# A change to a kernel

A Trainium2 kernel in raw Bass. Each change is traced through the code before it is run; then its result is given, and at the end why.

## The inputs

From the reference program:

~~~python
kernel_name = 'mk_seq_postln_d1_jaxref_r8_70a1f8'
_drawn_inputs = setup_inputs
def setup_inputs(seed: int=0):
    np.random.seed(seed)
    _w = jnp.asarray
    def _L0_attn_setup():
        import jax, jax.numpy as jnp
        import numpy as np
        LN_EPS = 1e-05
        key = jax.random.key(seed)
        ks = jax.random.split(key, 5)
        B, S, E, H = (4, 128, 128, 16)
        sd = E ** (-0.5)
        return {'x': jax.random.normal(ks[0], (B, S, E), jnp.float32), 'Wq': jax.random.normal(ks[1], (E, E), jnp.float32) * sd, 'Wk': jax.random.normal(ks[2], (E, E), jnp.float32) * sd, 'Wv': jax.random.normal(ks[3], (E, E), jnp.float32) * sd, 'bias_table': jax.random.normal(ks[4], (2 * S - 1, H), jnp.float32) * 0.02, 'ln_gamma': jnp.ones((E,), jnp.float32), 'ln_beta': jnp.zeros((E,), jnp.float32)}
    _L0_attn_in = _L0_attn_setup()
    def _L0_ffn_setup():
        import jax, jax.numpy as jnp
        import numpy as np
        B, T, D, FF, E, TOP_K = (8, 256, 128, 512, 8, 2)
        key = jax.random.key(seed)
        kx, kr, k1, k2 = jax.random.split(key, 4)
        x = jax.random.normal(kx, (B, T, D), dtype=jnp.float32)
        Wr = jax.random.normal(kr, (E, D), dtype=jnp.float32) * 0.02
        W1 = jax.random.normal(k1, (E, D, FF), dtype=jnp.float32) * 0.02
        W2 = jax.random.normal(k2, (E, FF, D), dtype=jnp.float32) * 0.02
        return {'x': x, 'Wr': Wr, 'W1': W1, 'W2': W2}
    _L0_ffn_in = _L0_ffn_setup()
    _d = {'L0_attn_x': _L0_attn_in['x'], 'L0_attn_Wq': _L0_attn_in['Wq'], 'L0_attn_Wk': _L0_attn_in['Wk'], 'L0_attn_Wv': _L0_attn_in['Wv'], 'L0_attn_bias_table': _L0_attn_in['bias_table'], 'L0_attn_ln_gamma': _L0_attn_in['ln_gamma'], 'L0_attn_ln_beta': _L0_attn_in['ln_beta'], 'L0_ffn_Wr': _L0_ffn_in['Wr'], 'L0_ffn_W1': _L0_ffn_in['W1'], 'L0_ffn_W2': _L0_ffn_in['W2']}
    _x0 = _d['L0_attn_x']
    _d['L0_attn_x'] = jax.random.normal(jax.random.fold_in(jax.random.key(seed), 1), (2, 1024, 128), dtype=_x0.dtype)
    del _x0
    return _d
def setup_inputs(seed=0):
    import zlib
    import numpy as np
    out = dict(_drawn_inputs(seed))
    spreads = {'L0_attn_ln_gamma': (1.0, 0.2), 'L0_attn_ln_beta': (0.0, 0.1)}
    factors = {}
    for name, (base, spread) in spreads.items():
        noise = np.random.default_rng([zlib.crc32(name.encode()), seed]).standard_normal(out[name].shape)
        drawn = base * np.exp(spread * noise) if base else spread * noise
        out[name] = jnp.asarray(drawn.astype(out[name].dtype))
    for name, factor in factors.items():
        out[name] = (out[name] * factor).astype(out[name].dtype)
    return out
~~~

## The kernel

This version passes the check below. Parts that the changes do not touch are left out, as marked.

~~~python
from contextlib import ExitStack
import numpy as np
import concourse.bass as bass
from concourse import mybir
F32 = mybir.dt.float32
BF16 = mybir.dt.bfloat16
I32 = mybir.dt.int32
U32 = mybir.dt.uint32
ALU = mybir.AluOpType
ACT = mybir.ActivationFunctionType
AX_X = mybir.AxisListType.X
P = 128
B, S, E = 2, 1024, 128
H = 16
D = E // H
N = B * S
NT = N // P
TABLE = 255
SCALE = float(E) ** -0.5
LN_EPS = 1e-5
NE, FF = 8, 512
CHUNK = 2 * N // NE
FC = FF // P
Q_PARTS = [0, 0, 0, 1, 1, 2]
K_PARTS = [0, 1, 2, 0, 1, 0]
ROWS = D * len(Q_PARTS)
MROWS = 3
HROWS = 64
KROWS = ROWS + MROWS
PAIRS = H // 2
HALF = 512
GH = 4
NG = H // GH
KC = S // P
UNITS = B * (S // HALF) * NG
GROUP = 3
TILES = [(c, hh) for c in range(KC) for hh in range(GH)]
GROUPS = [TILES[i:i + GROUP] for i in range(0, len(TILES), GROUP)]
GPU = len(GROUPS)
RING = 4
ITER_UNITS = NG
ITERS = UNITS // ITER_UNITS
GPI = GPU * ITER_UNITS
ST = HALF // P
VW = 32
ROWF = E + 1
UNIT_DMAS = 5
ROUTE_UNIT = 1
ZROWS = 4
V_ITER = 15
CONST_STEPS = 22
SAFE = 36.0
def build(nc, x_rows, x_t, w_qkv_t, bias_toeplitz, bias_last, gamma, beta, wr_t, w1, w2, out):
    ctx = ExitStack()
    with ctx:
        def sb(name, shape, dt=F32):
            return ctx.enter_context(nc.sbuf_tensor(name, shape, dt))
        def psum(name, shape, dt=F32):
            return ctx.enter_context(nc.psum_tensor(name, shape, dt))
        def sem(name):
            return ctx.enter_context(nc.semaphore(name))
        q_op = nc.dram_tensor("q_op", (B, PAIRS, 2, KROWS, S), BF16, kind="Internal").ap()
        k_op = nc.dram_tensor("k_op", (B, PAIRS, 2, KROWS, S), BF16, kind="Internal").ap()
        by_rank = nc.dram_tensor("by_rank", (NE * N, ROWF), F32, kind="Internal").ap()
        by_slot = nc.dram_tensor("by_slot", (2 * N, E), F32, kind="Internal").ap()
# ... lines 66 to 69 left out
        is_safe = sb("is_safe", [1, 1], I32)
        row_max = sb("row_max", [P, GH * KC])
        neg_max = sb("neg_max", [GH * KC, 2, P])
        max_part = sb("max_part", [GH * KC, MROWS, P], BF16)
        xt_sb = sb("xt_sb", [P, N])
        wqkv_sb = sb("wqkv_sb", [P, 3 * E])
        part = [sb(f"part{j}", [P, 2, N], BF16) for j in range(3)]
        resid = sb("resid", [P, 2, HALF])
        v_aug = sb("v_aug", [P, B * KC, H * VW])
        toep = sb("toep", [P, H, 2 * P])
        last_bc = sb("last_bc", [P, E])
        gamma_bc = sb("gamma_bc", [P, E])
        beta_bc = sb("beta_bc", [P, E])
        xb = sb("xb", [P, NT, E])
        wr_sb = sb("wr_sb", [P, NE])
        wr_c = sb("wr_c", [P, NE])
        ident = sb("ident", [P, P])
        ones = sb("ones", [P, P])
        tri = sb("tri", [P, P], BF16)
        ones_bf = sb("ones_bf", [P, P], BF16)
        pad_rows = sb("pad_rows", [B * PAIRS * 2, 2, HALF], BF16)
        zero_fill = sb("zero_fill", [P, ZROWS * ROWF])
        vsum = sb("vsum", [P, B, 3, E])
        ubase = sb("ubase", [P, B, 3, E])
        corr_t = sb("corr_t", [P, B * NG, 2 * P])
        bias_out = sb("bias_out", [P, NT, E])
        q_g = [sb(f"q_g{i}", [P, 2, HALF], BF16) for i in range(2)]
        k_g = [sb(f"k_g{i}", [P, 2, S], BF16) for i in range(2)]
        v_g = [sb(f"v_g{i}", [P, KC, GH * VW]) for i in range(2)]
        probs = sb("probs", [P, RING, GROUP, HALF])
        out_t = [sb(f"out_t{i}", [P, HALF]) for i in range(2)]
# ... lines 101 to 152 left out
        bank = [psum(f"bank{i}", [P, HALF]) for i in range(2)]
# ... lines 154 to 159 left out
        part1_ready = sem("part1_ready")
        resid_ready = sem("resid_ready")
        part2_ready = sem("part2_ready")
        part3_ready = sem("part3_ready")
# ... lines 164 to 177 left out
        v_copied = sem("v_copied")
        vsum_ready = sem("vsum_ready")
        base_ready = sem("base_ready")
        corr_ready = sem("corr_ready")
        corr_copied = sem("corr_copied")
# ... lines 183 to 193 left out
        v_step = sem("v_step")
# ... lines 195 to 232 left out
        SETUP_SLOTS = [scores[i // 3][:, i % 3, :] for i in range(6)] + [bank[0][:], bank[1][:]]
        def settle(engine):
            engine.sem_inc(settled, 1)
        def piece(j, i):
            b, t, th = i // 4, i % 2, i // 2 % 2
            return part[j][:, t, b * S + th * HALF:b * S + (th + 1) * HALF]
        def store_part(engine, b, j):
            for t, op, parts in ((0, q_op, Q_PARTS), (1, k_op, K_PARTS)):
                for i in range(len(parts)):
                    if parts[i] == j:
                        engine.dma_start(op[b, :, :, i * D:(i + 1) * D, :].rearrange("p a d s -> (p a) d s"),
                                         part[j][:, t, b * S:(b + 1) * S]).then_inc(parts_stored[b], 16)
        block = ctx.enter_context(nc.Block())
        @block.sync
        def _(sp):
# ... lines 248 to 251 left out
            sp.dma_start(toep[:], bias_toeplitz).then_inc(aux_loaded[0], 16)
            sp.dma_start(last_bc[:], bias_last.broadcast_to([P, E])).then_inc(aux_loaded[4], 16)
            for j, ready in enumerate((part1_ready, part2_ready, part3_ready)):
                sp.wait_ge(ready, 4)
# ... lines 256 to 261 left out
            with sp.Fori(0, B) as b:
                sp.wait_ge(batch_stored, b + 1)
                settle(sp)
                with sp.Fori(0, S // HALF) as half:
                    for g in range(NG):
                        i = g % 2
                        sp.wait_ge(unit_done, sp.snap(b * (NG * S // HALF) + half * NG + g + 1))
                        qs = bass.ds(half * HALF, HALF)
                        for a in range(2):
# ... lines 271 to 273 left out
                            sp.dma_start(q_g[i][rows, :, :], q_op[bass.ds(b, 1), 2 * g:2 * g + 2, a, :, qs]
                                         .rearrange("o p r s -> r (o p) s")).then_inc(operands_loaded[i], 16)
                        sp.dma_start(v_g[i][:], v_aug[:, bass.ds(b * KC, KC), g * GH * VW:(g + 1) * GH * VW]
                                     ).then_inc(operands_loaded[i], 16)
            with sp.Fori(0, NE // 2) as c2:
# ... lines 279 to 299 left out
        def _(pool):
            steps = [0]
            def step(ins):
                steps[0] += 1
                ins.then_inc(const_step, 1)
# ... lines 305 to 307 left out
            for i, op in enumerate((q_op, k_op)):
                pool.dma_start(op.rearrange("b p a r s -> (b p a) r s")[:, ROWS:KROWS, :]
                               .rearrange("x r (h s) -> x (r h) s", s=HALF),
                               pad_rows[:, i:i + 1, :].broadcast_to([B * PAIRS * 2, MROWS * S // HALF, HALF])
                               ).then_inc(pads_stored, 16)
            step(nc.gpsimd.memset(ones[:], 1.0))
            step(nc.gpsimd.memset(ident[:], 0.0))
            step(nc.gpsimd.memset(ones_bf[:], 1.0))
# ... lines 316 to 324 left out
            va = v_aug[:].rearrange("p c (h w) -> p c h w", w=VW)
            step(nc.gpsimd.memset(va[:, 0:KC, :, D:VW], 0.0))
            step(nc.gpsimd.memset(va[:, KC:, :, D:VW], 0.0))
            pool.wait_ge(const_step, 14)
            step(nc.gpsimd.memset(va[:, :, :, D:D + 1], 1.0))
            step(nc.gpsimd.memset(expo[:], -0.5))
            step(nc.gpsimd.iota(iota8[:], pattern=[[0, ST], [1, NE]], base=0, channel_multiplier=0,
                                allow_small_or_imprecise_dtypes=True))
            step(nc.gpsimd.iota(ids[:], pattern=[[1, 2], [2 * P, NT]], base=0, channel_multiplier=2))
            step(nc.gpsimd.iota(slot_j[:], pattern=[[P, 4 * NE]], base=0, channel_multiplier=1,
                                allow_small_or_imprecise_dtypes=True))
            step(nc.gpsimd.memset(carry[:], 0.0))
            step(nc.gpsimd.memset(carry_bf[:], 0.0))
# ... lines 338 to 346 left out
            pool.dma_start(xb[:], x_rows.rearrange("(t p) d -> p t d", p=P)).then_inc(aux_loaded[1], 16)
            pool.dma_start(gamma_bc[:], gamma.broadcast_to([P, E])).then_inc(aux_loaded[2], 16)
            pool.dma_start(beta_bc[:], beta.broadcast_to([P, E])).then_inc(aux_loaded[3], 16)
            pool.wait_ge(aux_loaded[1], 16)
            pool.wait_ge(aux_loaded[3], 16)
            nc.gpsimd.tensor_tensor(xb[:], xb[:], beta_bc[:].unsqueeze(1).broadcast_to([P, NT, E]), ALU.add
                                    ).then_inc(xb_ready, 1)
            fill = by_rank.rearrange("(p f r) d -> p f (r d)", p=P, r=ZROWS)
            n_fill = fill.shape[1]
            for i in range(2):
                pool.wait_ge(operands_loaded[i], 2 * UNIT_DMAS * 16)
                pool.dma_start(fill[:, i * n_fill // 2:(i + 1) * n_fill // 2, :],
                               zero_fill[:].unsqueeze(1).broadcast_to([P, n_fill // 2, ZROWS * ROWF])
                               ).then_inc(rank_zeroed, 16)
            pool.sem_inc(pay_free, 1)
            g_steps = [0]
            def own(ins, base=0):
                g_steps[0] += 1
                ins.then_inc(g_step, 1)
                pool.wait_ge(g_step, base + g_steps[0])
                settle(pool)
            def inverse_roots(n, base):
                own(nc.gpsimd.tensor_scalar(var_eps[:, 0:n], mv[:, 0:n, 1], LN_EPS, None, ALU.add), base)
                nc.gpsimd.tensor_tensor(rstd[:, 0:n], var_eps[:, 0:n], expo[:, 0:n], ALU.pow).then_inc(rstd_ready, 1)
            G_ITER = 5
# ... lines 372 to 396 left out
            def gather(i):
                for t in range(4):
                    pool.indirect_dma_start(out=xg[i][:, t, :], out_offset=None, in_=by_rank,
                                            in_offset=bass.IndirectOffsetOnAxis(ap=gidx[i][:, t:t + 1], axis=0)
                                            ).then_inc(gathered[i], 16)
            def take_slots(i, c):
                return nc.gpsimd.tensor_copy(slot_to[:, bass.ds(c * 4, 4)].unsqueeze(2), xg[i][:, :, E:E + 1].bitcast(I32))
            def scatter(i, c):
                for t in range(4):
                    pool.indirect_dma_start(out=by_slot, in_=y_g[i][:, t, :], in_offset=None,
                                            out_offset=bass.IndirectOffsetOnAxis(ap=sidx[i][:, t:t + 1], axis=0)
                                            ).then_inc(slots_sent[i], 16)
            def work_off(i, c, base, turned=True, ahead=True):
                if turned:
                    pool.wait_ge(xg_turned, c + 2)
# ... lines 412 to 451 left out
        def _(act):
            act.dma_start(wr_sb[:], wr_t).then_inc(aux_loaded[5], 16)
            for i in range(9):
                if i < 8:
                    act.wait_ge(proj_ready, i + 1)
                    nc.scalar.copy(piece(0, i), SETUP_SLOTS[i]).then_inc(part1_ready, 1)
                if i > 0:
                    act.wait_ge(resid_ready, i)
                    nc.scalar.copy(piece(1, i - 1), resid[:, (i - 1) % 2, :]).then_inc(part2_ready, 1)
            for i in range(4):
                act.wait_ge(v_ready, i + 1)
                nc.scalar.copy(v_aug[:, 4 * i:4 * i + 4, :].rearrange("p c (h w) -> p c h w", w=VW)[:, :, :, 0:D],
                               SETUP_SLOTS[i].rearrange("p (c h d) -> p c h d", c=4, d=D)).then_inc(v_copied, 1)
            for n in range(B * NG):
                act.wait_ge(corr_ready, n + 1)
                nc.scalar.copy(corr_t[:, n, :], bank[n % 2][:, 0:2 * P]).then_inc(corr_copied, 1)
            act.wait_ge(safe_known, 1)
            with act.If(act.value_load(is_safe[:]) == 0):
                act.wait_ge(batch_stored, 2)
                for i in range(2):
                    act.wait_ge(operands_loaded[i], UNIT_DMAS * 16)
                with act.Fori(0, B) as b:
                    for g in range(NG):
                        for a in range(2):
                            rows = slice(a * HROWS, a * HROWS + KROWS)
                            for op, to in ((k_op, max_k), (q_op, max_q)):
                                act.dma_start(to[rows, :, :],
                                              op[bass.ds(b, 1), 2 * g:2 * g + 2, a].rearrange("o p r s -> r (o p) s")
                                              ).then_inc(max_loaded, 16)
                        act.wait_ge(max_split, act.snap(b * NG + g + 1))
                        for j in range(MROWS):
                            act.dma_start(q_op[bass.ds(b, 1), 2 * g:2 * g + 2, :, ROWS + j, :]
                                          .rearrange("o p a (t s) -> (o p a) t s", s=P),
                                          max_part[:, j, :]).then_inc(max_stored, 16)
                        act.wait_ge(max_stored, act.snap(b * (NG * MROWS * 16) + (g + 1) * MROWS * 16))
                    settle(act)
                for i in range(2):
                    for a in range(2):
                        act.dma_start(q_g[i][a * HROWS:a * HROWS + KROWS, :, :],
                                      q_op[0, 2 * i:2 * i + 2, a, :, 0:HALF].rearrange("p r s -> r p s")
                                      ).then_inc(max_loaded, 16)
                act.wait_ge(max_loaded, B * NG * 64 + 64)
            act.sem_inc(maxima_known, 1)
            with act.Fori(0, ITERS) as it:
                for n in range(GPI):
                    size = len(GROUPS[n % GPU])
                    act.wait_ge(scores_ready, act.snap(it * GPI + n + 1))
                    nc.scalar.activation(probs[:, n % RING, 0:size, :], scores[n % 2][:, 0:size, :], ACT.Exp,
                                         scale=SCALE).then_inc(probs_ready, 1)
            act.wait_ge(gap_ready, 1)
            nc.scalar.activation(e_gap[:], gap[:], ACT.Exp).then_inc(e_ready, 1)
            act.wait_ge(const_step, CONST_STEPS)
            nc.scalar.activation(act_spare[:], ones[:, 0:1], ACT.Gelu)
            with act.Fori(0, NE // 2) as c2:
                for i in range(2):
                    for f in range(FC):
                        act.wait_ge(hidden_ready, act.snap(c2 * (2 * FC) + i * FC + f + 1))
                        nc.scalar.activation(h_t[i][:, f, :], SETUP_SLOTS[f], ACT.Gelu).then_inc(gelu_done, 1)
            act.wait_ge(weights_ready, 1)
            for q in range(4):
                act.wait_ge(slots_loaded[q], 16)
                for t in range(ST * q, ST * (q + 1)):
                    ins = nc.scalar.activation(slots[:, t, 0:E], slots[:, t, 0:E], ACT.Identity,
                                               scale=w_pair[:, 0, t:t + 1])
                ins.then_inc(slot0_weighted, 1)
            for q in range(4):
                act.wait_ge(shift_ready, q + 1)
                for t in range(ST * q, ST * (q + 1) if q < 3 else NT - ST // 2):
                    ins = nc.scalar.activation(x1_all[:, t, :], x1_all[:, t, :], ACT.Identity,
                                               bias=shift[:, t:t + 1], scale=rstd[:, t:t + 1])
                ins.then_inc(out_ready, 1)
        @block.tensor
        def _(pe):
            pe.sem_inc(unit_done, 2)
            pe.sem_inc(chunk_done, 2)
            pe.wait_ge(wx_loaded[4], 16)
            def keep_clock_up(n):
                for _ in range(n):
                    nc.tensor.matmul(bank[1][:], ones_bf[:], part[0][:, 0, 0:HALF], start=True, stop=True)
            for i in range(8):
                b, t, th = i // 4, i % 2, i // 2 % 2
                if t == 0:
                    pe.wait_ge(wx_loaded[2 * b + th], 16)
                tok = b * S + th * HALF
                nc.tensor.matmul(SETUP_SLOTS[i], wqkv_sb[:, t * E:(t + 1) * E], xt_sb[:, tok:tok + HALF],
                                 start=True, stop=True).then_inc(proj_ready, 1)
            for i in range(4):
                pe.wait_ge(resid_ready, i + 1)
                for c in range(4):
                    tok = (4 * i + c) * P
                    last = nc.tensor.matmul(SETUP_SLOTS[i][:, c * E:(c + 1) * E], xt_sb[:, tok:tok + P],
                                            wqkv_sb[:, 2 * E:3 * E], start=True, stop=True)
                last.then_inc(v_ready, 1)
            pe.wait_ge(const_step, CONST_STEPS)
            pe.wait_ge(aux_loaded[0], 16)
            pe.wait_ge(aux_loaded[5], 16)
            for b in range(B):
                for g in range(NG):
                    n = b * NG + g
                    if n == 0:
                        pe.wait_ge(resid_ready, 8)
                    if g == 0:
                        pe.wait_ge(v_copied, 2 * (b + 1))
                    if n == NG:
                        pe.wait_ge(bound_ready, 1)
                        nc.tensor.matmul(SETUP_SLOTS[4][0:1, 0:P], bound[:], ident[:], start=True, stop=True
                                         ).then_inc(bound_turned, 1)
                    if n >= 2:
                        pe.wait_ge(corr_copied, n - 1)
                    if n == NG + 2:
                        for bb in range(B):
                            pe.wait_ge(vsum_ready, bb + 1)
                            last = nc.tensor.matmul(SETUP_SLOTS[2 + 3 * bb][:, 0:3 * E], ones[:],
                                                    vsum[:, bb].rearrange("p k e -> p (k e)"), start=True, stop=True)
                        last = nc.tensor.matmul(SETUP_SLOTS[5][:, 3 * E:3 * E + NE], ones[:], wr_sb[:],
                                                start=True, stop=True)
                        last.then_inc(base_ready, 1)
                    for kc, cols in ((KC - 1, slice(0, 2 * P)), (KC - 2, slice(P, 2 * P))):
                        for hh in range(GH):
                            h = GH * g + hh
                            last = nc.tensor.matmul(bank[n % 2][32 * hh:32 * hh + VW, 0:cols.stop - cols.start],
                                                    v_aug[:, b * KC + kc, h * VW:(h + 1) * VW], toep[:, h, cols],
                                                    start=(kc == KC - 1), stop=(kc == KC - 2))
                    last.then_inc(corr_ready, 1)
            for b in range(B):
                pe.wait_ge(corr_copied, NG * (b + 1))
                if b == 1:
                    pe.wait_ge(safe_known, 1)
                for g in range(NG):
                    for st in range(2):
                        last = nc.tensor.transpose(scores[b][:, st, g * P:(g + 1) * P],
                                                   corr_t[:, b * NG + g, st * P:(st + 1) * P], ident[:])
                last.then_inc(corr_turned, 1)
            keep_clock_up(14)
            pe.wait_ge(bias_ready, 2)
            pe.wait_ge(wr_centred, 1)
            def score_group(n, i, k, u):
                if k == 0:
                    pe.wait_ge(operands_loaded[i], u)
                for j, (c, hh) in enumerate(GROUPS[k]):
                    pair, a = hh // 2, hh % 2
                    rows = slice(a * HROWS, (a + 1) * HROWS)
                    last = nc.tensor.matmul(scores[n % 2][:, j, :], k_g[i][rows, pair, c * P:(c + 1) * P],
                                            q_g[i][rows, pair, :], start=True, stop=True)
                last.then_inc(scores_ready, 1)
            def value_group(n, i, k):
                for j, (c, hh) in enumerate(GROUPS[k]):
                    last = nc.tensor.matmul(bank[i][32 * hh:32 * hh + VW, :], v_g[i][:, c, hh * VW:(hh + 1) * VW],
                                            probs[:, n % RING, j, :], start=(c == 0), stop=(c == KC - 1))
                if k == GPU - 1:
                    last.then_inc(unit_done, 1)
            def turn_outputs(u, it, wait):
                i = u % 2
                pe.wait_ge(out_copied, wait)
                for st in range(ST):
                    last = nc.tensor.transpose(bank[i][:, st * P:(st + 1) * P], out_t[i][:, st * P:(st + 1) * P],
                                               ident[:])
                last.then_inc(out_turned, 1)
            def turn_y(it, units_read):
                pe.wait_ge(y_ln_ready, it + 1)
                pe.wait_ge(out_read, units_read + 1)
                for t in range(ST):
                    last = nc.tensor.transpose(bank[0][:, t * P:(t + 1) * P], y_ln[:, t, :], ident[:])
                last.then_inc(y_ln_turned, 1)
            def route_logits(it):
                pe.wait_ge(y_ln_t_copied, it + 1)
                for t in range(ST):
                    last = nc.tensor.matmul(bank[0][:, t * NE:(t + 1) * NE], y_ln_t[:, t * P:(t + 1) * P], wr_c[:],
                                            start=True, stop=True)
                last.then_inc(logits_ready, 1)
            def route_ranks(it):
                pe.wait_ge(mask_ready, it + 1)
                for t in range(ST):
                    o = bank[0][:, t * NE:(t + 1) * NE]
                    nc.tensor.matmul(o, ones_bf[:], carry_bf[:], start=True, stop=False)
                    for s in range(t):
                        nc.tensor.matmul(o, ones_bf[:], mask[:, s, :], start=False, stop=False)
                    last = nc.tensor.matmul(o, tri[:], mask[:, t, :], start=False, stop=True)
                last.then_inc(ranks_ready, 1)
            def unit(u, it, hooks=(), ahead=True):
                i = u % 2
                hooks = dict(hooks)
                for k in range(GPU):
                    n = u * GPU + k
                    pe.wait_ge(probs_ready, it * GPI + n + 1)
                    if k + 2 < GPU:
                        score_group(n + 2, i, k + 2, None)
                    elif ahead:
                        nu = u + 1
                        score_group(n + 2, nu % 2, k + 2 - GPU,
                                    it * (UNIT_DMAS * 16 * 2) + UNIT_DMAS * 16 * (nu // 2 + 1))
                    if k == 0 and not (isinstance(it, int) and it == 0 and u == 0):
                        pe.wait_ge(out_read, it * ITER_UNITS + u)
                        if u == ROUTE_UNIT + 1:
                            pe.wait_ge(ranks_read, it + 1)
                    value_group(n, i, k)
                    if k == 2 and not (isinstance(it, int) and it == 0 and u == 0):
                        turn_outputs((u - 1) % ITER_UNITS, it, it * ITER_UNITS + u)
                    if k in hooks:
                        hooks[k]()
            with pe.If(pe.value_load(is_safe[:]) == 0):
                with pe.Fori(0, B * NG) as n:
                    pe.wait_ge(max_loaded, pe.snap(n * 64 + 64))
                    for j in range(GH * KC):
                        pair, a, st = j // KC // 2, j // KC % 2, j % KC
                        rows = slice(a * HROWS, a * HROWS + ROWS)
                        pe.wait_ge(max_taken, pe.snap(n * (GH * KC) + j + 1))
                        for c in range(2):
                            last = nc.tensor.matmul(scores[j % 2][:, c, :], max_q[rows, pair, st * P:(st + 1) * P],
                                                    max_k[rows, pair, c * HALF:(c + 1) * HALF], start=True, stop=True)
                        last.then_inc(max_scores, 1)
                    pe.wait_ge(max_taken, pe.snap(n * (GH * KC) + GH * KC + 2))
                    nc.tensor.transpose(bank[0][0:GH * KC, 0:P], row_max[:], ident[:]).then_inc(max_turned, 1)
            pe.wait_ge(operands_loaded[0], UNIT_DMAS * 16)
            pe.wait_ge(maxima_known, 1)
            for k in range(2):
                for_k = GROUPS[k]
                for j, (c, hh) in enumerate(for_k):
                    pair, a = hh // 2, hh % 2
                    rows = slice(a * HROWS, (a + 1) * HROWS)
                    last = nc.tensor.matmul(scores[k][:, j, :], k_g[0][rows, pair, c * P:(c + 1) * P],
                                            q_g[0][rows, pair, :], start=True, stop=True)
                last.then_inc(scores_ready, 1)
            unit(0, 0)
# ... lines 676 to 690 left out
            pe.wait_ge(rows_ready, ITERS)
            nc.tensor.matmul(bank[0][:, 0:NE], ones_bf[:], carry_bf[:], start=True, stop=True).then_inc(counts_ready, 1)
            def turn_rows(i, c, n):
                pe.wait_ge(gathered[i], n)
                for t in range(4):
                    last = nc.tensor.transpose(bank[i][:, t * P:(t + 1) * P], xg[i][:, t, 0:E], ident[:])
                last.then_inc(xg_turned, 1)
            def first_product(i, c, n):
                pe.wait_ge(w_loaded[i], n)
                pe.wait_ge(xg_copied, c + 1)
                for f in range(FC):
                    nc.tensor.matmul(SETUP_SLOTS[f], w1_g[i][:, f * P:(f + 1) * P], xg_t[i], start=True, stop=True
                                     ).then_inc(hidden_ready, 1)
            def second_product(i, c, n):
                pe.wait_ge(gelu_done, n)
                for f in range(FC):
                    last = nc.tensor.matmul(SETUP_SLOTS[4], w2_g[i][:, f, :], h_t[i][:, f, :],
                                            start=(f == 0), stop=(f == FC - 1))
                last.then_inc(chunk_done, 1)
            def turn_out(c):
                pe.wait_ge(y_copied, c + 1)
                for t in range(4):
                    last = nc.tensor.transpose(SETUP_SLOTS[5][:, t * P:(t + 1) * P], y_t[:, t * P:(t + 1) * P], ident[:])
                last.then_inc(y_turned, 1)
            def chunk(i, c, last=False):
                if not last:
                    n = 1 - i
                    turn_rows(n, c + 1, c * 32 + (64 + 32 * i))
                    second_product(i, c, c * FC + FC)
                    first_product(n, c + 1, c * 16 + (32 + 16 * i))
                else:
                    second_product(i, c, c * FC + FC)
                turn_out(c)
            pe.wait_ge(slots_known, 1)
            pe.wait_ge(rows_sent, UNITS // NG * 2 * ST * 16)
            keep_clock_up(16)
            turn_rows(0, 0, 64)
            first_product(0, 0, 32)
            with pe.Fori(0, NE // 2 - 1) as c2:
                for i in range(2):
                    chunk(i, pe.snap(c2 * 2 + i))
            chunk(0, NE - 2)
            chunk(1, NE - 1, last=True)
        @block.vector
        def _(dve):
            dve.sem_inc(out_read, 1)
            dve.sem_inc(ranks_read, 1)
            steps = [0]
            def own(ins, base=0):
                steps[0] += 1
                ins.then_inc(v_step, 1)
                dve.wait_ge(v_step, base + steps[0])
            for i in range(9):
                if i < 8:
                    dve.wait_ge(part1_ready, i + 1)
                    if i >= 2:
                        dve.wait_ge(part3_ready, i - 1)
                    nc.vector.tensor_tensor(resid[:, i % 2, :], SETUP_SLOTS[i], piece(0, i), ALU.subtract
                                            ).then_inc(resid_ready, 1)
                if i > 0:
                    dve.wait_ge(part2_ready, i)
                    nc.vector.tensor_tensor(piece(2, i - 1), resid[:, (i - 1) % 2, :], piece(1, i - 1), ALU.subtract
                                            ).then_inc(part3_ready, 1)
            for t in range(2):
                ins = nc.vector.tensor_reduce(qk_max[:, t:t + 1], part[0][:, t, :], AX_X, ALU.max,
                                              apply_absolute_value=True)
            own(ins)
            nc.vector.tensor_tensor(bound[:], qk_max[:, 0:1], qk_max[:, 1:2], ALU.mult).then_inc(bound_ready, 1)
            dve.wait_ge(const_step, CONST_STEPS)
            for b in range(B):
                dve.wait_ge(v_copied, 2 * (b + 1))
                va = v_aug[:, b * KC:(b + 1) * KC, :].rearrange("p c (h w) -> p h w c", w=VW)
                vs = [vsum[:, b, k].rearrange("p (h d) -> p h d", d=D) for k in range(3)]
                own(nc.vector.tensor_reduce(vs[0], va[:, :, 0:D, 0:KC - 2], AX_X, ALU.add))
                own(nc.vector.tensor_tensor(vs[1], vs[0], va[:, :, 0:D, KC - 2], ALU.add))
                nc.vector.tensor_tensor(vs[2], vs[1], va[:, :, 0:D, KC - 1], ALU.add).then_inc(vsum_ready, 1)
            dve.wait_ge(bound_turned, 1)
            own(nc.vector.tensor_reduce(head_bound[:], SETUP_SLOTS[4][0:1, 0:P].rearrange("p (h d) -> p h d", d=D),
                                        AX_X, ALU.add))
            own(nc.vector.tensor_reduce(bound_max[:], head_bound[:], AX_X, ALU.max))
            nc.vector.tensor_scalar(is_safe[:], bound_max[:], SAFE / (SCALE * 1.01), None, ALU.is_le
                                    ).then_inc(safe_known, 1)
            dve.wait_ge(base_ready, 1)
            dve.wait_ge(aux_loaded[4], 16)
            nc.vector.scalar_tensor_tensor(out=wr_c[:], in0=SETUP_SLOTS[5][:, 3 * E:3 * E + NE], scalar=-1.0 / E,
                                           in1=wr_sb[:], op0=ALU.mult, op1=ALU.add).then_inc(wr_centred, 1)
            for b in range(B):
                own(nc.vector.tensor_tensor(ubase[:, b], SETUP_SLOTS[2 + 3 * b][:, 0:3 * E].rearrange("p (k e) -> p k e", k=3),
                                            last_bc[:].unsqueeze(1).broadcast_to([P, 3, E]), ALU.mult))
            for b in range(B):
                ins = nc.vector.tensor_copy(bias_out[:, b * KC + 2:(b + 1) * KC, :],
                                            ubase[:, b, 2:3, :].broadcast_to([P, KC - 2, E]))
            own(ins)
            for b in range(B):
                dve.wait_ge(corr_turned, b + 1)
                nc.vector.tensor_tensor(
                    bias_out[:, b * KC:b * KC + 2, :].rearrange("p t (h d) -> p t h d", d=D),
                    scores[b][:, 0:2, :].rearrange("p t (h w) -> p t h w", w=VW)[:, :, :, 0:D],
                    ubase[:, b, 0:2, :].rearrange("p t (h d) -> p t h d", d=D), ALU.add).then_inc(bias_ready, 1)
            dve.sem_inc(max_taken, 2)
            dve.wait_ge(safe_known, 1)
            with dve.If(dve.value_load(is_safe[:]) == 0):
                with dve.Fori(0, B * NG) as n:
                    for j in range(GH * KC):
                        dve.wait_ge(max_scores, dve.snap(n * (GH * KC) + j + 1))
                        nc.vector.tensor_reduce(row_max[:, j:j + 1], scores[j % 2][:, 0:2, :].rearrange("p c s -> p (c s)"),
                                                AX_X, ALU.max).then_inc(max_taken, 1)
                    dve.wait_ge(max_turned, dve.snap(n + 1))
                    nc.vector.tensor_scalar(neg_max[:, 0, :], bank[0][0:GH * KC, 0:P], -1.0, None, ALU.mult
                                            ).then_inc(max_step, 1)
                    dve.wait_ge(max_step, dve.snap(n * 4 + 1))
                    nc.vector.tensor_copy(max_part[:, 0, :], neg_max[:, 0, :]).then_inc(max_step, 1)
                    dve.wait_ge(max_step, dve.snap(n * 4 + 2))
                    nc.vector.tensor_tensor(neg_max[:, 1, :], neg_max[:, 0, :], max_part[:, 0, :], ALU.subtract
                                            ).then_inc(max_step, 1)
                    dve.wait_ge(max_step, dve.snap(n * 4 + 3))
                    nc.vector.tensor_copy(max_part[:, 1, :], neg_max[:, 1, :]).then_inc(max_step, 1)
                    dve.wait_ge(max_step, dve.snap(n * 4 + 4))
                    nc.vector.tensor_tensor(max_part[:, 2, :], neg_max[:, 1, :], max_part[:, 1, :], ALU.subtract
                                            ).then_inc(max_split, 1)
            def read_unit(u, it):
                i = u % 2
                dve.wait_ge(unit_done, it * ITER_UNITS + u + 3)
                nc.vector.tensor_copy(out_t[i][:], bank[i][:]).then_inc(out_copied, 1)
                dve.wait_ge(out_turned, it * ITER_UNITS + u + 1)
                turned = bank[i][:].rearrange("p (t h w) -> p t h w", t=ST, w=VW)
                own(nc.vector.reciprocal(rden[:], turned[:, :, :, D]), base[0])
                nc.vector.tensor_tensor(
                    attn[:, :, u * GH * D:(u + 1) * GH * D].rearrange("p t (h d) -> p t h d", d=D),
                    turned[:, :, :, 0:D], rden[:].unsqueeze(3).broadcast_to([P, ST, GH, D]), ALU.mult
                ).then_inc(out_read, 1)
            base = [0]
            def statistics(src, n, at=0):
                for t in range(n):
                    ins = nc.vector.bn_stats(stats[:, at + t, :], src(t))
                own(ins, base[0])
                settle(dve)
                for t in range(n):
                    ins = nc.vector.bn_aggr(mv[:, at + t, :], stats[:, at + t, :])
                ins.then_inc(var_ready, 1)
            def normalise(out_ap, src, n, at=0):
                for t in range(n):
                    ins = nc.vector.tensor_scalar(out_ap(t), src(t), mv[:, at + t, 0:1], rstd[:, at + t:at + t + 1],
                                                  ALU.subtract, ALU.mult)
                return ins
            def first_norm(it):
                dve.wait_ge(out_read, it * ITER_UNITS + ITER_UNITS + 1)
                own(nc.vector.tensor_tensor(attn[:], attn[:], bias_out[:, bass.ds(it * ST, ST), :], ALU.add), base[0])
                statistics(lambda t: attn[:, t, :], ST)
                dve.wait_ge(var_ready, it * 2 + 1)
                for t in range(ST):
                    ins = nc.vector.scalar_tensor_tensor(out=y_ln[:, t, :], in0=attn[:, t, :], scalar=mv[:, t, 0:1],
                                                         in1=gamma_bc[:], op0=ALU.subtract, op1=ALU.mult)
                own(ins, base[0])
                dve.wait_ge(rstd_ready, it * 2 + 1)
                for t in range(ST):
                    ins = nc.vector.scalar_tensor_tensor(out=y_ln[:, t, :], in0=y_ln[:, t, :], scalar=rstd[:, t:t + 1],
                                                         in1=xb[:, bass.ds(it * ST + t, 1), :].rearrange("p o e -> p (o e)"),
                                                         op0=ALU.mult, op1=ALU.add)
                ins.then_inc(y_ln_ready, 1)
                dve.wait_ge(y_ln_ready, it + 1)
                statistics(lambda t: y_ln[:, t, :], ST)
            def second_norm(it):
                dve.wait_ge(rstd_ready, it * 2 + 2)
                dve.wait_ge(pay_free, it + 1)
                normalise(lambda t: pay[0][:, t, 0:E], lambda t: y_ln[:, t, :], ST).then_inc(x1_ready, 1)
            def take_turned(it):
                dve.wait_ge(y_ln_turned, it + 1)
                nc.vector.tensor_copy(y_ln_t[:], bank[0][:]).then_inc(y_ln_t_copied, 1)
            def route(it):
                dve.wait_ge(logits_ready, it + 1)
                own(nc.vector.tensor_copy(logits[:], bank[0][:, 0:ST * NE].rearrange("p (t e) -> p t e", e=NE)), base[0])
                settle(dve)
                for t in range(ST):
                    ins = nc.vector.max(top8[:, t, :], logits[:, t, :])
# ... lines 866 to 870 left out
                nc.vector.tensor_tensor(vals[:, :, bass.ds(it * ST, ST)], top8[:, :, 0:2].rearrange("p t k -> p k t"),
                                        rstd[:, 0:ST].unsqueeze(1).broadcast_to([P, 2, ST]), ALU.mult)
                own(nc.vector.tensor_copy(idx_f[:], idx8[:, :, 0:2].rearrange("p t k -> p k t")), base[0])
                for k in range(2):
                    ins = nc.vector.tensor_tensor(onehot[:, k], iota8[:],
                                                  idx_f[:, k].unsqueeze(2).broadcast_to([P, ST, NE]), ALU.is_equal)
                own(ins, base[0])
                nc.vector.tensor_tensor(mask[:], onehot[:, 0], onehot[:, 1], ALU.add).then_inc(mask_ready, 1)
# ... lines 879 to 929 left out
            def copy_rows(i, c):
                dve.wait_ge(xg_turned, c + 1)
                nc.vector.tensor_copy(xg_t[i], bank[i][:]).then_inc(xg_copied, 1)
            def copy_y(i, c, first=False):
                dve.wait_ge(chunk_done, c + 3)
                nc.vector.tensor_copy(y_t, SETUP_SLOTS[4]).then_inc(y_copied, 1)
                dve.wait_ge(y_turned, c + 1)
                if not first:
                    dve.wait_ge(slots_sent[i], c * 32 - 32 * i)
                nc.vector.tensor_copy(y_g[i], SETUP_SLOTS[5].rearrange("p (t d) -> p t d", d=E)).then_inc(y_ready, 1)
            copy_rows(0, 0)
            for c in range(2):
                copy_rows(1 - c, c + 1)
                copy_y(c, c, first=True)
            with dve.Fori(1, NE // 2 - 1) as c2:
                for i in range(2):
# ... lines 946 to 968 left out
_SHAPES = [("out_0_dram", (N, E))]
def kernel(**inputs):
# ... lines 971 to 989 left out
    args = [nc.dram_tensor(n, a.shape, mybir.dt.from_np(a.dtype), kind="ExternalInput").ap() for n, a in arrays.items()]
    out = nc.dram_tensor("out_y", (N, E), F32, kind="ExternalOutput").ap()
# ... lines 992 to 995 left out
~~~

## The check

Each version is built for the chip and then run in the instruction-level simulator with its race detector on. The run must end, and the outputs must be finite and agree with the reference within bounds. A version can fail by a data race, a semaphore race, a deadlock, NaN or inf, wrong values, a read of memory that it has not written, or a refusal by the build. The simulator fills memory that was never written with NaN and refuses most reads of bytes that still belong to an earlier tile.

## Change 1, to the kernel above

~~~diff
--- before.py
+++ after.py
@@ -543,6 +543,8 @@
                                             wqkv_sb[:, 2 * E:3 * E], start=True, stop=True)
                 last.then_inc(v_ready, 1)
             pe.wait_ge(const_step, CONST_STEPS)
+            pe.wait_ge(resid_ready, 8)
+            keep_clock_up(4)
             pe.wait_ge(aux_loaded[0], 16)
             pe.wait_ge(aux_loaded[5], 16)
             for b in range(B):
@@ -558,14 +560,6 @@
                                          ).then_inc(bound_turned, 1)
                     if n >= 2:
                         pe.wait_ge(corr_copied, n - 1)
-                    if n == NG + 2:
-                        for bb in range(B):
-                            pe.wait_ge(vsum_ready, bb + 1)
-                            last = nc.tensor.matmul(SETUP_SLOTS[2 + 3 * bb][:, 0:3 * E], ones[:],
-                                                    vsum[:, bb].rearrange("p k e -> p (k e)"), start=True, stop=True)
-                        last = nc.tensor.matmul(SETUP_SLOTS[5][:, 3 * E:3 * E + NE], ones[:], wr_sb[:],
-                                                start=True, stop=True)
-                        last.then_inc(base_ready, 1)
                     for kc, cols in ((KC - 1, slice(0, 2 * P)), (KC - 2, slice(P, 2 * P))):
                         for hh in range(GH):
                             h = GH * g + hh
@@ -573,6 +567,13 @@
                                                     v_aug[:, b * KC + kc, h * VW:(h + 1) * VW], toep[:, h, cols],
                                                     start=(kc == KC - 1), stop=(kc == KC - 2))
                     last.then_inc(corr_ready, 1)
+                for bb in range(B):
+                    pe.wait_ge(vsum_ready, bb + 1)
+                    last = nc.tensor.matmul(SETUP_SLOTS[2 + 3 * bb][:, 0:3 * E], ones[:],
+                                            vsum[:, bb].rearrange("p k e -> p (k e)"), start=True, stop=True)
+                last = nc.tensor.matmul(SETUP_SLOTS[5][:, 3 * E:3 * E + NE], ones[:], wr_sb[:],
+                                        start=True, stop=True)
+                last.then_inc(base_ready, 1)
             for b in range(B):
                 pe.wait_ge(corr_copied, NG * (b + 1))
                 if b == 1:
@@ -582,7 +583,7 @@
                         last = nc.tensor.transpose(scores[b][:, st, g * P:(g + 1) * P],
                                                    corr_t[:, b * NG + g, st * P:(st + 1) * P], ident[:])
                 last.then_inc(corr_turned, 1)
-            keep_clock_up(14)
+            keep_clock_up(10)
             pe.wait_ge(bias_ready, 2)
             pe.wait_ge(wr_centred, 1)
             def score_group(n, i, k, u):
@@ -778,15 +779,15 @@
                 own(nc.vector.tensor_tensor(ubase[:, b], SETUP_SLOTS[2 + 3 * b][:, 0:3 * E].rearrange("p (k e) -> p k e", k=3),
                                             last_bc[:].unsqueeze(1).broadcast_to([P, 3, E]), ALU.mult))
             for b in range(B):
-                ins = nc.vector.tensor_copy(bias_out[:, b * KC + 2:(b + 1) * KC, :],
-                                            ubase[:, b, 2:3, :].broadcast_to([P, KC - 2, E]))
-            own(ins)
-            for b in range(B):
                 dve.wait_ge(corr_turned, b + 1)
                 nc.vector.tensor_tensor(
                     bias_out[:, b * KC:b * KC + 2, :].rearrange("p t (h d) -> p t h d", d=D),
                     scores[b][:, 0:2, :].rearrange("p t (h w) -> p t h w", w=VW)[:, :, :, 0:D],
                     ubase[:, b, 0:2, :].rearrange("p t (h d) -> p t h d", d=D), ALU.add).then_inc(bias_ready, 1)
+            for b in range(B):
+                ins = nc.vector.tensor_copy(bias_out[:, b * KC + 2:(b + 1) * KC, :],
+                                            ubase[:, b, 2:3, :].broadcast_to([P, KC - 2, E]))
+            own(ins)
             dve.sem_inc(max_taken, 2)
             dve.wait_ge(safe_known, 1)
             with dve.If(dve.value_load(is_safe[:]) == 0):
~~~

### Trace

1. The hunks, in order.
 - PE after `const_step`: adds `pe.wait_ge(resid_ready, 8)` and `keep_clock_up(4)`. These touch `bank[1]`, `ones_bf` and `part[0][:, 0, 0:HALF]`.
 - PE correction loop: removes the `if n == NG + 2:` block (`vsum_ready` waits, `SETUP_SLOTS[2]`, `SETUP_SLOTS[5]`, `base_ready`).
 - PE: the same block is put back at the indentation of `for g`, without the `if`.
 - PE: `keep_clock_up(14)` becomes `keep_clock_up(10)`, on `bank[1]`.
 - DVE: the `bias_out` broadcast copies and their `own(ins)` move behind the two `corr_turned` additions.

2. Constants: H=16, GH=4, so NG=4, B=2, KC=8 and n runs 0..7. `SETUP_SLOTS[i]` is `scores[i // 3][:, i % 3, :]` for i below 6, then `bank[0]` and `bank[1]`. Slot 2 is `scores[0][:, 2]`, slot 4 is `scores[1][:, 1]`, slot 5 is `scores[1][:, 2]` and slot 7 is `bank[1]`. Each slot is 512 fp32, one 2 KiB bank.

3. First hunk: can the new matmuls write `bank[1]` while projection 7 is still being read there? ACT copies slot 7 to `piece(0, 7)` and raises `part1_ready` to 8. DVE waits on that before its slot 7 subtract, which raises `resid_ready` to 8. PE now waits for that 8, so both readers are done. `part[0]` columns 0..511 come from piece 0, written before `part1_ready` 1, which lies on the same chain. `ones_bf` is a counted pool step, covered by `CONST_STEPS`. The operands are bf16 in SBUF with an fp32 PSUM output of 512 columns, which is legal.

4. Can the wait on 8 block? DVE's loop needs `part1_ready` and `part2_ready` from ACT and its own `part3_ready`. ACT needs `proj_ready` up to 8 and `resid_ready`. PE has issued all eight projections by then, so 8 arrives. The later `n == 0` wait for the same value is merely redundant. `bank[1]` is next written by correction n=1 on the same engine, with start=True at kc=7, so nothing accumulates onto the filler.

5. Moved block: how often does it run? `for b in range(B):` stands at 12 spaces, `for g in range(NG):` at 16, and `last.then_inc(corr_ready, 1)` at 20, inside g. The added `for bb in range(B):` and `last.then_inc(base_ready, 1)` stand at 16. They are therefore in the body of `for b`, after the g loop. They run twice: after n=3 (b=0) and after n=7 (b=1). `base_ready` reaches 1, then 2.

6. First run, after n=3: is `vsum` there, and are slots 2 and 5 free? It waits for `vsum_ready` 1 and 2. DVE raises 2 only after `v_copied` 4, and ACT's four copies depend only on `v_ready`, already issued. DVE's wait on `bound_turned`, which PE raises at n=4, comes after both `vsum_ready` increments, so no cycle forms. Slot 2's reader, the third V copy, is covered by `v_copied` 4. Slot 5's last readers are covered by `resid_ready` 8. `wr_sb` is covered by `aux_loaded[5]`. The first run is clean.

7. What does DVE do next? It waits `bound_turned` 1 (PE at n=4, after the first run), makes `head_bound`, `bound_max` and `is_safe`, then `dve.wait_ge(base_ready, 1)` and `dve.wait_ge(aux_loaded[4], 16)`. The value 1 came from the first run. DVE then reads `SETUP_SLOTS[5][:, 3 * E:3 * E + NE]` for `wr_c`, and `SETUP_SLOTS[2 + 3 * bb][:, 0:3 * E]`, slots 2 and 5, for `ubase`.

8. Second run, after n=7: does anything hold PE until those reads are done? Its waits are `vsum_ready` 1 and 2, long met. Between n=4 and the second run PE waits `v_copied` 4, `bound_ready` 1 (met earlier, before the vsum work) and `corr_copied` 3..6. `corr_copied` comes from ACT, whose copies wait only on PE's `corr_ready`; ACT's `safe_known` wait stands behind that whole loop. None of these passes through DVE's reads of slots 2 and 5. The first PE waits that do so are `bias_ready` 2 and `wr_centred` 1, both behind the second run.

9. So the second matmuls write columns 0..383 of slots 2 and 5 and columns 384..391 of slot 5, the very bytes DVE reads at value 1, with no edge from those reads to those writes. In the reverse direction DVE does not wait for `base_ready` 2 either. The values written are the same sums, but the accesses remain unordered. The Trainium skill's PSUM page states that a TensorE write and a VectorE access on the same bank and quadrant at once raise `PSUM_COLLISION`, with colliding reads mostly returning wrong data, and that the hardware does not arbitrate. The four corrections and `aux_loaded[4]` only set the distance in time; a late `last_bc` load would push the `ubase` reads onto the second writes.

10. Is `base_ready` also a semaphore fault? One engine raises it twice, nothing clears it, and the only printed wait is for 1, which the first increment meets. MATMULs complete in program order, and no mixture of different engines' increments occurs. The damage is to the memory the wait was meant to protect.

11. Filler of 10: the loop before it waits `corr_copied` 8 at b=1, so ACT has finished with `bank[1]` after n=7. Later `bank[1]` use starts anew. This closes.

12. DVE reorder: does `ubase` exist before the additions? Both `ubase` products go through `own`, which waits, and they now stand directly ahead. `scores[b][:, 0:2]` is covered by `corr_turned`. The broadcast copies fill `bias_out` tiles 2..7 and 10..15, disjoint from the added tiles 0..1 and 8..9. The number of `own` calls before the main loop is unchanged, so `V_ITER` bases hold. `own(ins)` waits for the later copy before `first_norm` reads. PE may start scores at `bias_ready` 2, but the copies read only `ubase` in SBUF, so no bank is involved.

13. Weighing: build, numbers of increments and counted steps raise no objection, and nothing waits for ever. The one fault is the second execution of the base block, whose PSUM writes lack any order against DVE's reads of slots 2 and 5. The missing edge is there on every schedule, while wrong values would need actual overlap. The forecast is a data race reported on these banks; the version survives only if the detector judges by realised timing and DVE finishes first.

Verdict before the run: it fails with a data race (chance of passing: 8 in 100).

### Result

The version failed with a data race.

~~~text
PsumBankConflict: PSUM bank conflict (core 0): PE WRITE(scores0) and the earlier DVE READ(scores0) both use PSUM bank 2, partitions 0-31, and nothing orders them: the earlier instruction is DVE instruction #30 and engine PE is only synchronized with DVE instructions through #25.
Prior Instruction I-2610 : DVE TensorTensor out=[dt.float32@ubase_set:[[768, 128], [1, 384]]] in=[dt.float32@scores0_set+1024:[[1536, 128], [1, 384]], dt.float32@last_bc_set:[[128, 128], [0, 3], [1, 128]]] op=AluOpType.mult  update:S[v_step]++1
Current Instruction I-1344 :  PE Matmult wait:S[vsum_ready]>=1 out=[dt.float32@scores0_set+1024:[[1536, 128], [1, 384]]] in=[dt.float32@vsum_set:[[768, 128], [1, 384]], dt.float32@ones_set:[[128, 128], [1, 128]]] start_tensor_calc=True stop_tensor_calc=True tile_size=(128, 128) tile_position=(0, 0) 
~~~

## Trying a fix

Step 9 found this fault. The message's PE matmul I-1344 is slot 2's rewrite, `scores0` offset 1024; DVE I-2610, instruction #30, is the first `ubase` product, beyond PE's #25. Running the block once, after both batches, removes the rewrite and covers slot 5 as well.

~~~diff
--- before.py
+++ after.py
@@ -568,11 +568,11 @@
                                                     start=(kc == KC - 1), stop=(kc == KC - 2))
                     last.then_inc(corr_ready, 1)
-                for bb in range(B):
-                    pe.wait_ge(vsum_ready, bb + 1)
-                    last = nc.tensor.matmul(SETUP_SLOTS[2 + 3 * bb][:, 0:3 * E], ones[:],
-                                            vsum[:, bb].rearrange("p k e -> p (k e)"), start=True, stop=True)
-                last = nc.tensor.matmul(SETUP_SLOTS[5][:, 3 * E:3 * E + NE], ones[:], wr_sb[:],
-                                        start=True, stop=True)
-                last.then_inc(base_ready, 1)
+            for bb in range(B):
+                pe.wait_ge(vsum_ready, bb + 1)
+                last = nc.tensor.matmul(SETUP_SLOTS[2 + 3 * bb][:, 0:3 * E], ones[:],
+                                        vsum[:, bb].rearrange("p k e -> p (k e)"), start=True, stop=True)
+            last = nc.tensor.matmul(SETUP_SLOTS[5][:, 3 * E:3 * E + NE], ones[:], wr_sb[:],
+                                    start=True, stop=True)
+            last.then_inc(base_ready, 1)
             for b in range(B):
                 pe.wait_ge(corr_copied, NG * (b + 1))
~~~

After n=7 the sums are written once, and DVE reads them only after `base_ready` 1. The next writes to slots 2 and 5 stand behind `bias_ready` 2 and `wr_centred`. No cycle forms: `bound_turned` comes at n=4, and ACT's correction copies need nothing from `base_ready`. The remaining risk is a second race hidden by the first, in the added filler or the DVE reorder; the printed waits order both. Chance of passing: 93 in 100.

The patched version passed the check.

The pass confirms the cure: the sums are written once, ahead of every read that `base_ready` releases. No other printed place needs the same mend. The added filler and the DVE reorder passed together with it, so neither is proven alone, and the patched version was not run on a chip. Given up is the overlap of the `wr_c` and `ubase` work with the corrections n=4..7, which the failing version's first run allowed.

## Why change 1 failed

Two engines' accesses to one PSUM bank and quadrant must be ordered, whatever values they carry; the rule is from the message and the Trainium skill's PSUM page. A wait for a first increment does not protect its reads from a second execution of the writer. In the kernel before the change, `if n == NG + 2:` made the block run once. On a chip an overlap could raise `PSUM_COLLISION`; not run.

The trace in hindsight. The forecast was right. Steps 5, 8 and 9 decided it: two executions, no wait on DVE's reads, the same columns of slot 2.

Step 13 left open that the version "survives only if the detector judges by realised timing and DVE finishes first". The message settles this: DVE's read was the earlier instruction, and the check still refused the pair for want of an order.

The message names only the slot 2 pair; the slot 5 pairs of step 9 follow from the same code but are not shown by a message. One reason in step 6 is false: the slot 2 matmul stands behind `vsum_ready` 1 alone, which gives only `v_copied` 2, not 4. The third V copy is covered instead by `corr_copied` 1, which PE awaits at n=2 and which ACT raises after its four V copies, so the step's conclusion stands. In the patched version the block also stands behind the n=4 wait for `v_copied` 4.

To carry over. When a block loses its `if n == ...` guard and moves in a loop nest, count from the indentation how often it now runs. For each extra write, look for a wait that puts it behind the reads released by the first increment, or check that the reader waits for the last increment instead.
